# A change to a kernel

A Trainium2 kernel in raw Bass. Each change is traced through the code before it is run; then its result is given, and at the end why.

## The inputs

From the reference program:

~~~python
kernel_name = 'mk_audio_tower_d2_tok_audfeat512_r4_019aff'
~~~

The reference program's inputs, by name, type and shape:

~~~text
x: float32 [32, 500, 64]
L0_tok_weight: float32 [128, 192]
L0_tok_bias: float32 [1, 128]
L0_attn_theta_log: float32 [256]
L0_attn_nu_log: float32 [256]
L0_attn_gamma_log: float32 [256]
L0_attn_B_re: float32 [256, 128]
L0_attn_B_im: float32 [256, 128]
L0_attn_C_re: float32 [128, 256]
L0_attn_C_im: float32 [128, 256]
L0_attn_D: float32 [128, 128]
L0_ffn_gate_weight: float32 [16, 128]
L0_ffn_w1: float32 [16, 512, 128]
L0_ffn_w2: float32 [16, 128, 512]
L1_attn_Wq: float32 [128, 128]
L1_attn_Wk: float32 [128, 128]
L1_attn_Wv: float32 [128, 128]
L1_attn_Wo: float32 [128, 128]
L1_attn_idx_sample: int32 [38]
L1_ffn_w1: float32 [64, 128, 256]
L1_ffn_b1: float32 [64, 256]
L1_ffn_w2: float32 [64, 256, 128]
L1_ffn_b2: float32 [64, 128]
L1_ffn_router_w: float32 [128, 64]
L1_ffn_router_b: float32 [64]
~~~

## The kernel

This version passes the check below. Parts that the changes do not touch are left out, as marked.

~~~python
from contextlib import ExitStack
import concourse.bass as bass
from concourse import mybir
ALU = mybir.AluOpType
ACT = mybir.ActivationFunctionType
X = mybir.AxisListType.X
F32 = mybir.dt.float32
F16 = mybir.dt.float16
BF16 = mybir.dt.bfloat16
I32 = mybir.dt.int32
U32 = mybir.dt.uint32
B, L, D = 32, 166, 128
T = B * L
HALF = L // 2
NT = 2 * B
CH = 2 * L
NC = T // CH
# ... lines 18 to 21 left out
E0, FF0 = 16, 512
FC = FF0 // 128
E1, FF1, TOP1 = 64, 256, 42
HC = FF1 // 128
# ... lines 26 to 29 left out
GE, NG = 16, 4
TW, CW = 128, 384
NTW, NCW = 42, 14
TP = NTW * TW
WB = 896
NWB = TP // WB
LIFT = 16.0
ST = 384
NST = (2 * T + E0 * (ST - 1)) // ST
SHARE = 1.0 / 64
# ... lines 40 to 58 left out
    return nc.values_load_multi_w_load_instructions(cells, engines=[eng.engine], min_val=low, max_val=high)[1]
# ... lines 60 to 62 left out
    for _ in range(WARM):
        nc.tensor.matmul(k.bank[:, 7, :], k.sel[:, 0, :], k.sel[:, 0:4, :].rearrange("p a b -> p (a b)"), start=True, stop=True)
STEP = 4
LC = -(-L // STEP)
GB = 8
GC = GB * LC
NGR = B // GB
GTOK = GB * L
GT = -(-GTOK // TW)
KEPT = 3
PASSES = tuple((m, min(m + 3, GT)) for m in range(0, GT, 3))
TIMES = LC + STEP - 1
TABLE_ANGLE = 60
class RecurrenceTables:
    def __init__(self, nc, k, ctx):
        def sb(name, shape, dt=F32):
            return ctx.enter_context(nc.sbuf_tensor(f"lru_{name}", shape, dt))
# ... lines 80 to 94 left out
        self.w_out = sb("w_out", [128, STEP + 1, 2, 2, 128])
        self.b_turned = sb("b_turned", [128, 2, 3, 128])
        self.on_diag = sb("on_diag", [128, 2, 2, STEP, 128])
        self.w_in = sb("w_in", [128, 2, 2, STEP, 128])
# ... lines 99 to 110 left out
        self.done = k.semaphore("lru_tables_ready")
# ... lines 112 to 124 left out
    def pool_diagonals(self, pool, ident):
        pool.wait_ge(self.factors_made, 1)
        shape = [128, 2 * STEP, 128]
# ... lines 128 to 139 left out
    def act_turned_inputs(self, act):
        act.wait_ge(self.gammas, 1)
        act.wait_ge(self.b_product, 1)
        for p in range(2):
            turned = self.k.bank[:, 7, 2 * p * 128:(2 * p + 2) * 128]
            self.nc.scalar.activation(self.b_turned[:, p, 0:2].rearrange("p q d -> p (q d)"), turned, ACT.Copy,
                                      scale=self.par[:, 2, p:p + 1]).then_inc(self.done, 1)
# ... lines 147 to 151 left out
    def dve_tables(self, dve, made, count):
# ... lines 153 to 160 left out
        def exponential(out, x, cols):
# ... lines 162 to 168 left out
            src, dst = w[4], w[5]
            for c in (1.0 / 720, 1.0 / 120, 1.0 / 24, 1.0 / 6, 0.5, 1.0):
                step(v.scalar_tensor_tensor(dst, src, c, w[3], ALU.add, ALU.mult))
                src, dst = dst, src
# ... lines 173 to 216 left out
    def dve_out_tables(self, dve):
        v, work, w_out, w_cr, factor = self.nc.vector, self.work, self.w_out, self.w_cr, self.factor
# ... lines 219 to 232 left out
def constants_and_tokens(nc, k, x, w_tok, bias, tables):
    with ExitStack() as ctx:
        xs = ctx.enter_context(nc.sbuf_tensor("xs", [KT, 2, T], F32))
# ... lines 236 to 239 left out
        w_in = k.semaphore("tok_w_in")
# ... lines 241 to 244 left out
        made = k.semaphore("const_made")
        MADE = 8
        block = ctx.enter_context(nc.Block())
        @block.sync
        def _(sp):
            tables.sync_parameters(sp)
            sp.dma_start(wt[:], w_tok).then_inc(w_in, 16)
            sp.dma_start(bs[:], bias).then_inc(w_in, 16)
            for p in range(parts):
                cols = slice(p * per * CH, (p + 1) * per * CH)
                sp.dma_start(xs[:, :, cols], x[:, :, cols]).then_inc(x_in[p], 16)
                if p == 1:
                    tables.sync_weights(sp)
        @block.gpsimd
        def _(pool):
# ... lines 260 to 284 left out
        def _(pe):
            pe.wait_ge(w_in, 32)
            for p in range(parts):
                pe.wait_ge(x_in[p], 16)
                for cc in range(per):
                    c = p * per + cc
                    if c >= 4:
                        pe.wait_ge(h_ready, c - 3)
                    for q in range(2):
                        last = nc.tensor.matmul(k.bank[:, c % 4, 0:CH], wt[:, q, :], xs[:, q, c * CH:(c + 1) * CH],
                                                start=(q == 0), stop=(q == 1))
                    last.then_inc(prod, 1)
                if p == parts - 2:
                    pe.wait_ge(made, MADE)
                    tables.pe_turn_inputs(pe)
        @block.vector
        def _(dve):
            tables.dve_tables(dve, made, MADE)
        @block.scalar
        def _(act):
            act.wait_ge(w_in, 32)
            for c in range(NC):
                act.wait_ge(prod, c + 1)
                nc.scalar.activation(k.h[:, c * CH:(c + 1) * CH], k.bank[:, c % 4, 0:CH], ACT.Identity,
                                     bias=bs[:]).then_inc(h_ready, 1)
                if c == NC // 2:
                    tables.act_sines(act)
            tables.act_turned_inputs(act)
DEEP, AHEAD = 4, 3
class Statistics:
    def __init__(self, nc, k, ctx, name, width, tile, count, first, sq=None):
        self.nc, self.k = nc, k
        self.width, self.tile, self.count, self.first = width, tile, count, first
        self.per = width // tile
        self.tiles = count * self.per
        if sq is None:
            sq = ctx.enter_context(nc.sbuf_tensor(f"{name}_sq", [128, DEEP, width], F32))
        self.sq = sq
        self.st = ctx.enter_context(nc.sbuf_tensor(f"{name}_st", [tile, 4, self.tiles], F32))
        self.mean = k.semaphore(f"{name}_mean")
        self.centred = k.semaphore(f"{name}_centred")
        self.squared = k.semaphore(f"{name}_squared")
        self.var = k.semaphore(f"{name}_variance")
        self.root = k.semaphore(f"{name}_root")
        self.step = k.semaphore(f"{name}_step")
        self.ready = k.semaphore(f"{name}_rstd_ready")
# ... lines 331 to 419 left out
def norm_statistics(nc, k, name, table):
    with ExitStack() as ctx:
        stats = Statistics(nc, k, ctx, name, CH, HALF, NC, NC // 2)
        block = ctx.enter_context(nc.Block())
        @block.tensor
        def _(pe):
            stats.pe_most(pe)
            stats.pe_last(pe)
        @block.vector
        def _(dve):
            stats.dve_most(dve)
            stats.dve_begin(dve, 1)
            stats.dve_end(dve, 1)
        @block.scalar
        def _(act):
            stats.act_most(act, table)
            stats.act_root(act, 1)
# ... lines 437 to 440 left out
class Routing:
    def __init__(self, nc, k, ctx):
        def sb(name, shape, dt=F32):
            return ctx.enter_context(nc.sbuf_tensor(f"ro_{name}", shape, dt))
        self.nc, self.k = nc, k
        self.owner_i = sb("owner_i", [1, NST], I32)
        self.row_i = sb("row_i", [1, NST], I32)
        self.fill_i = sb("fill_i", [1, E0], I32)
        self.owned = sb("owned", [NST, 2, E0])
        self.sent = [k.semaphore(f"ro_rows_sent{p}") for p in range(2)]
        self.filled = k.semaphore("ro_ends_filled")
        self.rt = k.hc[0:E0, :]
    def begin(self, ctx, on_diag, work, va, room):
        nc, k = self.nc, self.k
        def sb(name, shape, dt=F32):
            return ctx.enter_context(nc.sbuf_tensor(f"ro_{name}", shape, dt))
        def sem(name):
            return k.semaphore(f"ro_{name}")
# ... lines 459 to 466 left out
        self.raw = room[:, cut:cut + 2 * GT * (128 + E0)].bitcast(F32).rearrange("p (n d) -> p n d", n=GT)
# ... lines 468 to 472 left out
        self.scale = sb("scale", [128, GT])
# ... lines 474 to 500 left out
        self.made = sem("made")
# ... lines 502 to 511 left out
        self.first = sem("rows_first")
# ... lines 513 to 520 left out
        self.kept = sem("weights_kept")
# ... lines 522 to 532 left out
    def token_bank(self, r, b):
        bank = (4 * r + b) % 2 if r < NGR - 1 else 2 + b
        m, end = PASSES[b]
# ... lines 536 to 576 left out
    def pe_products(self, pe, r, b, y_added, u_ready):
# ... lines 578 to 589 left out
        first, end = PASSES[b]
# ... lines 591 to 600 left out
    def pe_turn(self, pe, n):
# ... lines 602 to 605 left out
        first, end = PASSES[b]
# ... lines 607 to 614 left out
    def act_raw(self, act, r):
        sc = self.nc.scalar
        def keep(b):
            n = len(PASSES) * r + b
            first, end = PASSES[b]
# ... lines 620 to 623 left out
        def squares(b):
# ... lines 625 to 648 left out
    def act_keep(self, act, n):
        k, (r, b) = self.k, divmod(n, len(PASSES))
        first, end = PASSES[b]
# ... lines 652 to 672 left out
    def dve_choose(self, dve, r):
        v = self.nc.vector
        shape = [128, GT, E0]
# ... lines 676 to 686 left out
        v.scalar_tensor_tensor(self.mask[:].rearrange("p e n -> p n e"), self.left[:, :, 0:E0], CUT,
                               self.valid[:].unsqueeze(2).broadcast_to(shape), ALU.is_le, ALU.mult).then_inc(self.counted, 1)
# ... lines 689 to 697 left out
    def dve_place(self, dve, r):
        v, width = self.nc.vector, E0 * GT
        shape = [128, E0, GT]
# ... lines 701 to 722 left out
    def dve_tables(self, dve):
        v = self.nc.vector
        count, whole, ends, start, coef, share = (self.few[:, q] for q in range(6))
        rows, used = self.owner[:, 1], self.owner[:, 2]
        wide = [128, NST, E0 - 1]
# ... lines 728 to 746 left out
        self.link(dve, v.tensor_scalar(count, count, 1.0, None, ALU.max))
# ... lines 748 to 750 left out
        self.link(dve, v.reciprocal(share, count))
        v.tensor_tensor(self.owned[:, 0], self.owned[:, 0], share[0:NST], ALU.mult).then_inc(self.owned_made, 1)
BIG = float(1 << 20)
def recurrence(nc, k, tables, routing):
    a = k.a
    with ExitStack() as ctx:
        def sb(name, shape, dt=F32):
            return ctx.enter_context(nc.sbuf_tensor(f"lru_{name}", shape, dt))
        def sem(name):
            return k.semaphore(f"lru_{name}")
        w_out, w_in, lags, decay, b_turned, on_diag = (tables.w_out, tables.w_in, tables.lags, tables.decay, tables.b_turned,
                                                       tables.on_diag)
        PERG = NC // NGR
        UB = NGR
        diag = sb("diag", [128, 2, 4, HALF])
        ut = sb("ut", [128, UB, STEP, GC])
# ... lines 767 to 769 left out
        xc = sb("xc", [128, 2, GC])
        xsn = sb("xs", [128, 2, GC])
        state_of = sb("state", [128, 2, 2, 2, GB, LC + 1])
        piece = E0 * FF0 // NC
        room = k.weights[:, 1].rearrange("p a b -> p (a b)")
# ... lines 775 to 781 stand in the diff
        blank = sem("blank")
        in_product = sem("in_tables_product")
        lag_product = sem("lag_tables_product")
# ... lines 785 to 792 left out
        y_ready = sem("y_ready")
        y_added = sem("y_added")
        raw_in = [sem(f"w0_in{p}") for p in range(2)]
        w_high, w_wide = (sem(f"w0_{n}") for n in ("high", "wide"))
        block = ctx.enter_context(nc.Block())
        w0_first, w0_second = mixture.w0_parts
        @block.sync
        def _(sp):
            routing.sync_start(sp)
            for p in range(NC):
# ... lines 803 to 810 stand in the diff
            def diagonal(c):
                if c >= 2:
                    pool.wait_ge(spread, c - 1)
                g.tensor_tensor(diag[:, c % 2], k.ident[:, 0:HALF].unsqueeze(1).broadcast_to([128, 4, HALF]),
                                k.rstd[:, 4 * c:4 * c + 4].unsqueeze(2).broadcast_to([128, 4, HALF]),
                                ALU.mult).then_inc(diag_ready, 1)
            for c in range(2):
                diagonal(c)
            for c in range(2, NC):
                diagonal(c)
                if c == PERG + 1:
                    routing.pool_start(pool)
            for r in range(NGR):
                routing.pool_send(pool, r)
            mixture.pool_clear(pool)
        @block.scalar
        def _(act):
            sc = nc.scalar
            for p in range(2):
                act.wait_ge(in_product, p + 1)
                sc.activation(w_in[:, p].rearrange("p q m d -> p q (m d)"), k.bank[:, 2 + 2 * p:4 + 2 * p, :], ACT.Copy).then_inc(in_ready, 1)
            def widen(n):
                j, cols = n % 2, slice(n * piece, (n + 1) * piece)
                act.wait_ge(raw_in[j], 16 * (n // 2 + 1))
                sc.activation(w0_first[:, cols], wst[:, j, :], ACT.Copy).then_inc(w_high, 1)
                if n >= 2:
                    act.wait_ge(k.w0_split, n - 1)
                sc.activation(wide[:, j], wst[:, j, :], ACT.Copy, scale=1.0 / SHARE).then_inc(w_wide, 1)
            act.wait_ge(lag_product, 1)
            sc.activation(lags[:].rearrange("p j d -> p (j d)"), k.bank[:, 6, :], ACT.Copy).then_inc(lag_ready, 1)
# ... lines 841 to 853 left out
        def _(dve):
# ... lines 855 to 870 left out
            def state_part(g, p):
# ... lines 872 to 889 left out
                v.tensor_tensor(by_step(xc[:]), by_step(gs[:]), tab(cos, p), ALU.mult).then_inc(back, 1)
                v.tensor_tensor(by_step(xsn[:]), by_step(gs[:]), tab(sin, p), ALU.mult).then_inc(back, 1)
                dve.wait_ge(back, 2 * m + 2)
                if g >= 2:
                    dve.wait_ge(y_ready, STEP * (g - 1))
                for q, op in enumerate((ALU.subtract, ALU.add)):
                    v.tensor_tensor(state_of[:, g % 2, p, q, :, 1:], xc[:, q].rearrange("p (b s) -> p b s", b=GB),
                                    xsn[:, 1 - q].rearrange("p (b s) -> p b s", b=GB), op).then_inc(state, 1)
            def add(g, i):
                n = STEP * g + i
                steps = LC if i < L % STEP else LC - 1
                dve.wait_ge(y_ready, n + 1)
# ... lines 902 to 904 left out
            def split(n):
                cols = slice(n * piece, (n + 1) * piece)
                dve.wait_ge(w_high, n + 1)
                dve.wait_ge(w_wide, n + 1)
                v.scalar_tensor_tensor(w0_second[:, cols], w0_first[:, cols], 1.0 - 1.0 / SHARE, wide[:, n % 2], ALU.mult,
                                       ALU.add).then_inc(k.w0_split, 1)
            v.memset(ut[:], 0.0).then_inc(blank, 1)
            v.memset(state_of[:, :, :, :, :, 0:1], 0.0).then_inc(blank, 1)
# ... lines 913 to 953 left out
        def _(pe):
# ... lines 955 to 986 left out
            def output(g, i):
# ... lines 988 to 999 left out
                last.then_inc(y_ready, 1)
# ... lines 1001 to 1037 left out
            mixture.pe(pe)
class Normed:
    def __init__(self, nc, k, ctx, name, width=CH, tile=HALF):
        self.nc, self.k = nc, k
        self.width, self.tile, self.tiles = width, tile, width // tile
        self.diag = ctx.enter_context(nc.sbuf_tensor(f"{name}_diag", [128, 2, self.tiles, tile], F32))
        self.ut = ctx.enter_context(nc.sbuf_tensor(f"{name}_ut", [128, 2, width], F32))
        self.diag_ready = k.semaphore(f"{name}_diag_ready")
        self.spread = k.semaphore(f"{name}_rstd_spread")
        self.u_ready = k.semaphore(f"{name}_u_ready")
    def pool_diagonal(self, pool, c, j, stats):
        k, shape = self.k, [128, self.tiles, self.tile]
        pool.wait_ge(stats.ready, stats.part_of(c) + 1)
        pool.wait_ge(self.spread, c + 1)
        self.nc.gpsimd.tensor_tensor(
            self.diag[:, j], k.ident[:, 0:self.tile].unsqueeze(1).broadcast_to(shape),
            k.rstd[:, bass.ts(c, self.tiles)].unsqueeze(2).broadcast_to(shape), ALU.mult).then_inc(self.diag_ready, 1)
# ... lines 1055 to 1060 left out
    def dve_apply(self, dve, c, j):
        dve.wait_ge(self.spread, c + 3)
        self.nc.vector.tensor_tensor(self.ut[:, j, :], self.k.hc[:, bass.ts(c, self.width)], self.k.bank[:, j, 0:self.width],
                                     ALU.mult).then_inc(self.u_ready, 1)
# ... lines 1065 to 1071 stand in the diff
    def dve_sets(self, n):
        return n - n // self.BY_ACT
    def wait_summed(self, eng, n):
        if self.act_sums(n):
# ... lines 1076 to 1082 stand in the diff
        states = state_of.rearrange("p a b c d e -> p (a b c d e)")
        self.hsum = states[:, 0:FC * E0 * E0].rearrange("p (f x) -> p f x", f=FC)
# ... lines 1085 to 1091 stand in the diff
        self.silu = sem("silu_ready")
        self.summed = sem("silu_summed")
        self.parts_turned = sem("tile_sums_turned")
        self.parts_kept = sem("tile_sums_kept")
        self.by_expert = sem("expert_sums")
        self.gathered = sem("expert_gathered")
        self.y_ready = sem("y_ready")
        self.y_kept = sem("y_kept")
        self.out = sem("out_ready")
# ... lines 1101 to 1108 stand in the diff
        return self.span(c).stop - self.span(c).start
    def set_banks(self, j):
# ... lines 1111 to 1122 stand in the diff
            rows += load_rows(self.nc, sp, routing.row_i[0:1, first:min(first + 16, NST)], 0, SPARE)
        sp.wait_ge(routing.filled, 16 * (E0 + 1))
        for q, groups in enumerate((1, NGR - 1)):
            sp.wait_ge(routing.sent[q], 16 * 2 * groups * GT)
        for j in range(NST):
# ... lines 1128 to 1135 stand in the diff
        g.memset(self.ym[:], 0.0).then_inc(self.cleared, 1)
    def act(self, act):
        load_table(self.nc, self.k, 1, ACT.Silu)
# ... lines 1139 to 1148 left out
    def dve(self, dve):
# ... lines 1150 to 1159 left out
        v.tensor_copy(self.hsum[:, :, 0:E0 * E0:E0 + 1], k.bank[:, 1, 0:FC * E0].rearrange("p (f e) -> p f e", f=FC)).then_inc(self.gathered, 1)
        dve.wait_ge(self.y_ready, 1)
# ... lines 1162 to 1165 left out
    def pe(self, pe):
        t, k, routing = self.nc.tensor, self.k, self.routing
        FP, PARTS, SETS, RING = self.FP, self.PARTS, self.SETS, self.RING
        pe.wait_ge(k.w0_split, NC)
        pe.wait_ge(routing.slots, NGR)
        pe.wait_ge(routing.kept, NGR * len(PASSES))
        pe.wait_ge(routing.owners, 1)
        for j in range(NST):
# ... lines 1174 to 1176 left out
            pe.wait_ge(self.x_in[j % RING], 16 * (j // RING + 1))
            for f in range(FC):
# ... lines 1179 to 1181 left out
                for m in range(2):
                    last = t.matmul(self.set_banks(n)[:, f % FP], self.w0_parts[m][:, bass.ds(expert * FF0 + f * 128, 128)],
                                    self.xt[:, j % RING, m], start=(m == 0), stop=(m == 1))
                if f % FP == FP - 1:
                    last.then_inc(self.up, 1)
        pe.wait_ge(k.w2_in, 16 * 4)
        pe.wait_ge(self.silu, PARTS * NST)
        pe.wait_ge(self.summed, self.dve_sets(PARTS * NST))
        for f in range(FC):
# ... lines 1191 to 1194 left out
        for f in range(FC):
            last = t.matmul(k.bank[:, 1, f * E0:(f + 1) * E0], self.part_t[:, f * 128:(f + 1) * 128], routing.owned[:, 0], start=True, stop=True)
        last.then_inc(self.by_expert, 1)
# ... lines 1198 to 1204 stand in the diff
        for c in range(NCW):
            if c >= 4:
                pe.wait_ge(self.added, c - 3)
            t.matmul(k.bank[:, c % 4, 0:self.size(c)], self.ym[:], k.hc[:, self.span(c)], start=True, stop=True).then_inc(self.out, 1)
class Choice:
    def __init__(self, nc, k, ctx):
        def sb(name, shape, dt=F32):
            return ctx.enter_context(nc.sbuf_tensor(f"ch_{name}", shape, dt))
        self.nc, self.k = nc, k
        self.cand = sb("cand", [128, L + 8])
        self.best = sb("best", [128, 8])
        self.chosen = sb("chosen", [128, L])
        self.count = sb("count", [128, L])
        self.rank = sb("rank", [128, 2, L], BF16)
        self.rank_t = sb("rank_t", [HALF, 2, 2 * 128])
        self.measures = k.semaphore("ch_measures_turned")
        self.step = k.semaphore("ch_step")
        self.counted = k.semaphore("ch_counted")
        self.turned = k.semaphore("ch_counts_turned")
        self.kept = k.semaphore("ch_counts_kept")
        self.n = 0
# ... lines 1226 to 1229 left out
    def pe_measures(self, pe, g, m_all, cols):
# ... lines 1231 to 1246 left out
    def dve_number(self, dve, g):
# ... lines 1248 to 1253 left out
        v.tensor_tensor(self.count[:], self.count[:], self.chosen[:], ALU.mult).then_inc(self.counted, 1)
        dve.wait_ge(self.counted, g + 1)
        v.tensor_copy(self.rank[:, g], self.count[:]).then_inc(self.kept, 1)
# ... lines 1257 to 1262 left out
    def dve_keep(self, dve, g, cols):
        dve.wait_ge(self.turned, g + 1)
        self.nc.vector.tensor_copy(self.rank_t[:, :, g * 128:(g + 1) * 128],
                                   self.k.bank[0:HALF, 6, cols:cols + 256].rearrange("p (a b) -> p a b", a=2)).then_inc(self.kept, 1)
def sparse_attention(nc, k, spent):
    a = k.a
    with ExitStack() as ctx:
        def sb(name, shape, dt=F32):
            return ctx.enter_context(nc.sbuf_tensor(f"at_{name}", shape, dt))
        def sem(name):
            return k.semaphore(f"at_{name}")
        GR = HG * NU
        q_all = k.weights[0:HALF, 1].bitcast(F32).rearrange("p a b -> p (a b)").rearrange("p (n d) -> p n d", n=NT)
        kt_all = k.hc
        v_all = sb("v_all", [HALF, NT, 128])
# ... lines 1278 to 1281 left out
        uline = sb("uline", [HALF, NU])
# ... lines 1283 to 1286 left out
        made = sem("made")
        step = sem("choose_step")
        step_pe = sem("choose_product")
# ... lines 1290 to 1297 stand in the diff
            kx = sb1("kx", [HALF, 2, 4, 128])
            idx = sb1("idx", [HALF, NS], I32)
            pos = sb1("pos", [HALF, 3, NS])
            line = sb1("line", [HALF, 2])
            pick = sb1("pick", [HALF, 2, NS + 1])
            ksm = sb1("ksm", [128, 2, NH, NS + 1])
            peak = sb1("peak", [HALF, 2, NH])
            m_all = sb1("m_all", [HALF, 2, 2 * 128])
# ... lines 1306 to 1318 left out
            block = first.enter_context(nc.Block())
            def exists(c):
                return not isinstance(c, int) or 0 <= c < NC
            def chunks(eng, work):
                for c in range(2):
                    work(c, c)
                with eng.Fori(1, NC // 2 - 1) as i:
                    for j in range(2):
                        work(2 * i + j, j)
                for c in range(NC - 2, NC):
                    work(c, c % 2)
            SPLIT, CHOICE_COLS = NC // 2, 128
            TAKE, COUNT = SPLIT + 1, NC - 2
            def score_bank(j, q):
                return k.bank[0:HALF, 7 if q % 2 else 1 - j, 0:NH * (NS + 1)]
            @block.sync
            def _(sp):
                sp.dma_start(idx[:], a["idx"].partition_broadcast(HALF)).then_inc(small_in, 16)
# ... lines 1337 to 1355 stand in the diff
                g.memset(hmt[:], 1.0).then_inc(made, 1)
                g.memset(expand[:], 0.0).then_inc(made, 1)
                pool.wait_ge(made, 4)
# ... lines 1359 to 1369 left out
            @block.scalar
            def _(act):
                def work(c, j):
                    act.wait_ge(qt_ready, c + 1)
                    if exists(c - 2):
                        act.wait_ge(sc_ready, 4 * (c - 1))
                    nc.scalar.activation(qt[:, j], k.bank[:, 2, 0:CH], ACT.Copy).then_inc(q_copied, 1)
                    act.wait_ge(kt_ready, c + 1)
                    nc.scalar.activation(kt_all[:, chunk(c)], k.bank[:, 3, 0:CH], ACT.Copy).then_inc(kt_copied, 1)
                    if exists(c - 2):
                        act.wait_ge(ks_ready, 2 * (c - 1))
                    for q in range(4):
                        act.wait_ge(tok_ready, 4 * c + q + 1)
                        for m, dst in enumerate((q_all[:, bass.ds(4 * c + q, 1), :].rearrange("p a b -> p (a b)"),
                                                 v_all[:, bass.ds(4 * c + q, 1), :].rearrange("p a b -> p (a b)"),
# ... lines 1385 to 1390 stand in the diff
                act.wait_ge(step_pe, 1)
                nc.scalar.activation(v_mean[:], k.bank[:, 2, 0:B], ACT.Copy, scale=1.0 / L)
            @block.vector
            def _(dve):
# ... lines 1395 to 1418 left out
                stats.dve_most(dve, places)
                def normed(c, j):
# ... lines 1421 to 1425 left out
                    v.tensor_reduce(u_sum[:, bass.ts(c, 2)], ut[:, j].rearrange("p (b l) -> p b l", b=2), X,
                                    ALU.add).then_inc(u_summed, 1)
                def work(c, j):
# ... lines 1429 to 1434 left out
                    if isinstance(c, int) and c == TAKE:
                        choice.dve_take(dve, 0, CHOICE_COLS)
                    if isinstance(c, int) and c == COUNT:
                        choice.dve_keep(dve, 0, CHOICE_COLS)
                    for q in range(4):
# ... lines 1440 to 1443 left out
                        dve.wait_ge(sc_ready, m + 1)
                        v.tensor_reduce(peak[:, q % 2], sc[:, :, 0:NS], X, ALU.max).then_inc(peaked, 1)
# ... lines 1446 to 1451 stand in the diff
                            choice.dve_number(dve, 0)
                normed(0, 0)
                normed(1, 1)
                stats.dve_begin(dve, 1)
                stats.dve_end(dve, 1)
# ... lines 1457 to 1461 left out
                for c in range(SPLIT, NC):
                    work(c, c % 2)
            @block.tensor
            def _(pe):
                t = nc.tensor
                def query(c, j):
# ... lines 1468 to 1470 left out
                    t.matmul(k.bank[:, 2, 0:CH], w_qk[:, 0], ut[:, j], start=True, stop=True).then_inc(qt_ready, 1)
                def key(c, j):
                    if exists(c - 1):
                        pe.wait_ge(kt_copied, c)
                    t.matmul(k.bank[:, 3, 0:CH], w_qk[:, 2], ut[:, j], start=True, stop=True).then_inc(kt_ready, 1)
# ... lines 1476 to 1495 left out
                def work(c, j):
# ... lines 1497 to 1504 left out
                    if isinstance(c, int) and c == COUNT + 1:
                        pe.wait_ge(choice.kept, 2)
# ... lines 1507 to 1535 left out
                pe.wait_ge(u_summed, NC)
                pe.wait_ge(q_copied, NC)
# ... lines 1538 to 1541 left out
def attend(nc, k, q_all, kt_all, v_all, v_mean, w_o, hmu, choice, expand, uline, urow, hmt):
    with ExitStack() as ctx:
        def sb(name, shape, dt=F32):
            return ctx.enter_context(nc.sbuf_tensor(f"att_{name}", shape, dt))
        def sem(name):
            return k.semaphore(f"att_{name}")
# ... lines 1548 to 1580 left out
        block = ctx.enter_context(nc.Block())
# ... lines 1582 to 1585 left out
                for x in range(U):
                    step(U * i + x, x)
        def exists(b):
# ... lines 1589 to 1598 stand in the diff
            def exponentials(b, x):
                if not exists(b):
                    return
# ... lines 1602 to 1607 left out
            def turned_copy(b, x):
# ... lines 1609 to 1613 left out
                s.activation(pt[:, x % 2].rearrange("p a b -> p (a b)"), k.bank[0:HALF, 3, 0:4 * GR], ACT.Copy).then_inc(pt_ready, 1)
# ... lines 1615 to 1621 left out
            def step(b, x):
                if exists(b):
                    if exists(b - 2):
                        act.wait_ge(gathered, b - 1)
                    s.activation(qs[:, x % 2], q_all[:, bass.ts(b, 2), :], ACT.Copy).then_inc(staged, 1)
# ... lines 1627 to 1635 left out
        def _(dve):
# ... lines 1637 to 1644 left out
            def one_hots(b, x):
# ... lines 1646 to 1654 left out
                for half in range(2):
                    v.tensor_tensor(oh[:, x % 2, half].rearrange("p (h u) -> p h u", h=NH),
                                    rank_t[:, half, bass.ts(b, NH)].unsqueeze(2).broadcast_to([HALF, NH, NU]),
                                    uline[:].unsqueeze(1).broadcast_to([HALF, NH, NU]), ALU.is_equal).then_inc(onehot, 1)
# ... lines 1659 to 1718 left out
        def _(pe):
# ... lines 1720 to 1807 left out
            pe.wait_ge(choice.kept, 3)
# ... lines 1809 to 1815 left out
                values(b - 2, b - 2)
                scatter(b - 2, b - 2)
                turn(b - 1, b - 1)
# ... lines 1819 to 1825 stand in the diff
            return ctx.enter_context(nc.sbuf_tensor(f"ew_{name}", shape, dt))
        self.nc, self.k = nc, k
        self.raw = sb("raw", [128, 2, PIECE])
        self.left = sb("left", [128, PIECE])
        self.made = sb("made", [128, 2, 2, PIECE], F16)
        self.raw_in = [k.semaphore(f"ew_raw_in{p}") for p in range(2)]
        self.rounded = k.semaphore("ew_rounded")
        self.raw_read = k.semaphore("ew_raw_read")
        self.widened = k.semaphore("ew_widened")
        self.split = k.semaphore("ew_split")
    def place(self, n):
        mat, cols = n % GROUP // PIECES, slice(n % PIECES * PIECE, (n % PIECES + 1) * PIECE)
        if n < GROUP:
            return self.k.weights[:, 0, 2 * mat:2 * mat + 2, cols]
        return self.made[:, n % 2]
    def sync_load(self, sp, n):
        src = self.k.a["e_w1"] if n % GROUP < PIECES else self.k.a["e_w2"]
        if n >= 2:
            sp.wait_ge(self.raw_read, n - 1)
        first = n // GROUP * GE * HC * 128 + n % PIECES * PIECE
        sp.dma_start(self.raw[:, n % 2, :], src[:, first:first + PIECE]).then_inc(self.raw_in[n % 2], 16)
    def sync_keep(self, sp, n):
        if n < GROUP:
            return
# ... lines 1850 to 1864 stand in the diff
            raw, left, out = self.raw[:, n % 2, :], self.left[:], self.place(n)
            pool.wait_ge(self.raw_in[n % 2], 16 * (n // 2 + 1))
            if n - 2 >= GROUP:
                pool.wait_ge(self.k.kept_out[n % 2], 16 * ((n - GROUP) // 2))
            g.tensor_copy(out[:, 0], raw).then_inc(self.rounded, 1)
            pool.wait_ge(self.rounded, n + 1)
            if n:
                pool.wait_ge(self.split, n)
            g.tensor_tensor(left, raw, out[:, 0], ALU.subtract).then_inc(self.raw_read, 1)
            pool.wait_ge(self.raw_read, n + 1)
# ... lines 1875 to 1880 stand in the diff
        def sb(name, shape, dt=F32):
            return ctx.enter_context(nc.sbuf_tensor(f"m1_{name}", shape, dt))
        def sem(name):
            return k.semaphore(f"m1_{name}")
# ... lines 1885 to 1889 left out
        PARTS_Y = ((0, 4), (4, TB))
# ... lines 1891 to 1893 left out
        ut = norm.ut
        router = sb("router", [128, E1])
        rb = sb("rb", [128, E1])
        b1 = sb("b1", [128, E1, HC])
        b2 = sb("b2", [E1, 128])
        u_first = sb("u_first", [128, TP], F16)
        u_second = sb("u_second", [128, TP], F16)
# ... lines 1901 to 1911 left out
        squares = h0[:].rearrange("p a b c -> p (a b c)").bitcast(F32)[:, 0:DEEP * CW].rearrange("p (n c) -> p n c", n=DEEP)
        stats = Statistics(nc, k, ctx, "n4", CW, TW, NCW, 6, squares)
# ... lines 1914 to 1930 left out
        up = [sem(f"up{c}") for c in range(HC)]
        gelu = [sem(f"gelu{c}") for c in range(HC)]
        first_of = [sem(f"hidden_first{c}") for c in range(HC)]
        second_of = [sem(f"hidden_second{c}") for c in range(HC)]
        passed_pool = sem("pool_passed")
        y_ready = [sem(f"y_ready{q}") for q in range(2)]
# ... lines 1937 to 1941 left out
        block = ctx.enter_context(nc.Block())
# ... lines 1943 to 1953 left out
        def _(sp):
            for dst, src in ((router[:], a["router"]), (rb[:], a["router_b"].partition_broadcast(128)), (b1[:], a["e_b1"]),
                             (b2[:], a["e_b2"])):
                sp.dma_start(dst, src).then_inc(small_in, 16)
            def weights(grp):
                if grp >= 2:
                    sp.wait_ge(y_ready[1], (grp - 1) * NWB * GE + KEEP)
                for m in range(4):
                    sp.dma_start(k.weights[:, grp % 2, m], k.kept[grp - 1, :, m]).then_inc(group_in, 16)
            def store(tb):
                cols = slice(tb * WB, min((tb + 1) * WB, T))
                sp.wait_ge(h_added, tb + 1)
                sp.dma_start(out[:, cols], k.h[:, cols]).then_inc(stored, 16)
            for grp in range(1, NG):
                weights(grp)
            for tb in range(NWB):
                store(tb)
            sp.wait_ge(stored, 16 * NWB)
        @block.gpsimd
        def _(pool):
# ... lines 1974 to 1977 left out
            def u_lows(c):
                pool.wait_ge(u_high, c + 1)
                g.tensor_tensor(u_second[:, span(c)], ut[:, c % 2], u_first[:, span(c)], ALU.subtract).then_inc(u_low, 1)
# ... lines 1981 to 2004 left out
        def _(act):
# ... lines 2006 to 2063 left out
        def _(dve):
# ... lines 2065 to 2157 left out
        def _(pe):
# ... lines 2159 to 2209 left out
            def down_of(grp, tb, e, q):
                it = number(grp, tb, e)
                start, end = PARTS_Y[q]
# ... lines 2213 to 2279 left out
def audio_tower(nc, a, out):
    k = Kernel()
    k.a = a
    with ExitStack() as ctx:
        def sb(name, shape, dt=F32):
            return ctx.enter_context(nc.sbuf_tensor(name, shape, dt))
        early = []
        def semaphore(name):
            early.append(nc.alloc_semaphore(name=name))
            return early[-1]
        k.semaphore = lambda name: ctx.enter_context(nc.semaphore(name))
        k.bank = ctx.enter_context(nc.psum_tensor("bank", [128, 8, 512], F32))
# ... lines 2292 to 2300 left out
        k.weights = sb("weights", [128, 2, 4, GE * HC * 128], F16)
        k.w0_split = k.semaphore("w0_split")
        k.w2_in = k.semaphore("w0_down_in")
        k.slots = nc.dram_tensor("expert_slots", (SPARE + ST, 2 * 128), F16, kind="Internal").ap()
        k.kept = nc.dram_tensor("expert_factors", (NG - 1, 128, 4, GE * HC * 128), F16, kind="Internal").ap()
        k.comb = nc.dram_tensor("expert_shares", (E1, TP), F32, kind="Internal").ap()
        k.kept_out = [k.semaphore(f"expert_factors_out{p}") for p in range(2)]
# ... lines 2308 to 2359 left out
~~~

## The check

Each version is built for the chip and then run in the instruction-level simulator with its race detector on. The run must end, and the outputs must be finite and agree with the reference within bounds. A version can fail by a data race, a semaphore race, a deadlock, NaN or inf, wrong values, a read of memory that it has not written, or a refusal by the build. The simulator fills memory that was never written with NaN and refuses most reads of bytes that still belong to an earlier tile.

## Change 1, to the kernel above

~~~diff
--- before.py
+++ after.py
@@ -775,7 +775,7 @@
         raw_room, room = room[:, 8 * piece:], room[:, 0:8 * piece].bitcast(F32).rearrange("p (a b c) -> p a b c", a=2, b=2)
         wst, wide = room[:, 0], room[:, 1]
         routing.begin(ctx, on_diag[:], tables.work[:], va[:], raw_room)
-        mixture = FirstMixture(nc, k, routing, ut[:], state_of[:], xc[:], xsn[:])
+        mixture = FirstMixture(nc, k, routing, w_in[:], w_out[:], ut[:], state_of[:], xc[:], xsn[:])
         diag_ready = sem("diag_ready")
         spread = sem("rstd_spread")
         u_ready = sem("u_ready")
@@ -803,8 +803,9 @@
                 if p >= 2:
                     sp.wait_ge(w_wide, p - 1)
                 sp.dma_start(wst[:, p % 2, :], a["w1"][:, p * piece:(p + 1) * piece]).then_inc(raw_in[p % 2], 16)
+            mixture.sync_second(sp, y_ready)
             routing.sync_fill(sp)
-            mixture.sync(sp, y_ready)
+            mixture.sync(sp)
         @block.gpsimd
         def _(pool):
             g = nc.gpsimd
@@ -1065,7 +1066,6 @@
 class FirstMixture:
     RING, SETS, PARTS = 8, 4, 2
     FP = FC // PARTS
-    W2_AT = (3, 8, 13)
     BY_ACT = 6
     def act_sums(self, n):
         return n % self.BY_ACT == self.BY_ACT - 1
@@ -1076,7 +1076,7 @@
             eng.wait_ge(self.silu, n + 1)
         else:
             eng.wait_ge(self.summed, self.dve_sets(n + 1))
-    def __init__(self, nc, k, routing, ut, state_of, xc, xsn):
+    def __init__(self, nc, k, routing, w_in, w_out, ut, state_of, xc, xsn):
         def sem(name):
             return k.semaphore(f"m0_{name}")
         self.nc, self.k, self.routing = nc, k, routing
@@ -1085,7 +1085,6 @@
         self.ym = states[:, FC * E0 * E0:FC * E0 * E0 + 128]
         self.part = xc.rearrange("p q c -> p (q c)")[:, 0:NST * FC].rearrange("p (n f) -> p n f", f=FC)
         self.part_t = xsn.rearrange("p q c -> p (q c)")[0:NST, 0:FC * 128]
-        self.xt = ut.rearrange("p g i c -> p (g i c)")[:, 0:self.RING * ST].bitcast(F16).rearrange("p (n m t) -> p n m t", n=self.RING, m=2)
         self.cleared = sem("outputs_cleared")
         self.x_in = [sem(f"x_in{p}") for p in range(self.RING)]
         self.up = sem("up_ready")
@@ -1101,8 +1100,12 @@
         self.added = sem("out_added")
         w0 = k.weights[:, 0].rearrange("p a b -> p (a b)")
         self.w0_parts = w0[:, 0:E0 * FF0], w0[:, E0 * FF0:]
-        k.w0_down = k.weights[:, 1].bitcast(F32).rearrange("p a b -> p (a b)")
-        self.w2 = k.w0_down.rearrange("p (e f d) -> p e f d", e=E0, f=FC)
+        quarter = E0 * FC * 128 // 4
+        flat_ut = ut.rearrange("p g i c -> p (g i c)")
+        homes = (k.weights[:, 1].bitcast(F32).rearrange("p a b -> p (a b)")[:, 0:quarter], w_in.rearrange("p a b c d -> p (a b c d)"),
+                 w_out.rearrange("p a b c d -> p (a b c d)")[:, 0:quarter], flat_ut[:, self.RING * ST:self.RING * ST + quarter])
+        self.xt = flat_ut[:, 0:self.RING * ST].bitcast(F16).rearrange("p (n m t) -> p n m t", n=self.RING, m=2)
+        self.w2 = [home.rearrange("p (e f d) -> p e f d", e=E0 // 4, f=FC) for home in homes]
     def span(self, c):
         return slice(c * CW, min((c + 1) * CW, T))
     def size(self, c):
@@ -1111,12 +1114,14 @@
         return self.k.bank[:, self.FP * (j % self.SETS):self.FP * (j % self.SETS) + self.FP, 0:ST]
     def sync_down(self, sp, q):
         es = slice(q * E0 // 4, (q + 1) * E0 // 4)
-        sp.dma_start(self.w2[:, es], self.k.a["w2"][:, es]).then_inc(self.k.w2_in, 16)
-    def sync(self, sp, outputs_made):
+        sp.dma_start(self.w2[q], self.k.a["w2"][:, es]).then_inc(self.k.w2_in, 16)
+    def sync_second(self, sp, outputs_made):
+        sp.wait_ge(outputs_made, NC)
+        sp.wait_ge(self.k.w0_split, NC)
+        for q in range(4):
+            self.sync_down(sp, q)
+    def sync(self, sp):
         k, routing = self.k, self.routing
-        sp.wait_ge(outputs_made, NC)
-        sp.wait_ge(k.w0_split, NC)
-        self.sync_down(sp, 0)
         sp.wait_ge(routing.rows_made, 1)
         rows = []
         for first in range(0, NST, 16):
@@ -1128,8 +1133,6 @@
             if j >= self.RING:
                 sp.wait_ge(self.up, self.PARTS * (j - self.RING + 1))
             sp.dma_start_transpose(self.xt[:, j % self.RING], k.slots[bass.ds(rows[j], ST), :]).then_inc(self.x_in[j % self.RING], 16)
-            if j in self.W2_AT:
-                self.sync_down(sp, 1 + self.W2_AT.index(j))
     def pool_clear(self, pool):
         g = self.nc.gpsimd
         g.memset(self.hsum[:], 0.0).then_inc(self.cleared, 1)
@@ -1198,7 +1201,7 @@
         pe.wait_ge(self.gathered, 1)
         for f in range(FC):
             for x in range(E0):
-                last = t.matmul(k.bank[0:E0, 7, 0:128], self.hsum[:, f, x * E0:(x + 1) * E0], self.w2[:, x, f, :],
+                last = t.matmul(k.bank[0:E0, 7, 0:128], self.hsum[:, f, x * E0:(x + 1) * E0], self.w2[x // 4][:, x % 4, f, :],
                                 start=(x == 0 and f == 0), stop=(x == E0 - 1 and f == FC - 1))
         last.then_inc(self.y_ready, 1)
         pe.wait_ge(self.y_kept, 1)
@@ -1290,8 +1293,10 @@
         with ExitStack() as first:
             def sb1(name, shape, dt=F32):
                 return first.enter_context(nc.sbuf_tensor(f"at_{name}", shape, dt))
+            k.late_weights = LateWeights(nc, k, first)
             norm = Normed(nc, k, first, "at")
-            stats = Statistics(nc, k, first, "n3", CH, HALF, NC, NC // 2)
+            squares = k.late_weights.room[:, 0:DEEP * CH].rearrange("p (n c) -> p n c", n=DEEP)
+            stats = Statistics(nc, k, first, "n3", CH, HALF, NC, NC // 2, squares)
             ut = norm.ut
             w_qk = sb1("w_qk", [128, 3, 128])
             qt = sb1("qt", [128, 2, CH])
@@ -1337,19 +1342,31 @@
                 for q, name in enumerate(("wq", "wv", "wk")):
                     sp.dma_start(w_qk[:, q], a[name]).then_inc(small_in, 16)
                 sp.dma_start(w_o[:], a["wo"]).then_inc(small_in, 16)
-                k.expert_weights.sync_pieces(sp, *PIECES_SAMPLE)
+                k.expert_weights.sync_load(sp, 0)
+                k.expert_weights.sync_load(sp, 1)
+                sp.wait_ge(stats.var, NC + DEEP)
+                k.late_weights.sync_load(sp, 0)
+                k.late_weights.sync_load(sp, 1)
+                for n in range(2 * GROUP):
+                    for s in range(2):
+                        k.late_weights.sync_load(sp, 2 * n + 2 + s)
+                        k.late_weights.sync_keep(sp, 2 * n + s)
+                    if n:
+                        k.expert_weights.sync_keep(sp, n - 1)
+                    if 1 <= n < 2 * GROUP - 1:
+                        k.expert_weights.sync_load(sp, n + 1)
+                k.expert_weights.sync_keep(sp, 2 * GROUP - 1)
             @block.gpsimd
             def _(pool):
                 g = nc.gpsimd
                 nc.clear_and_free_semaphores(spent)
                 g.iota(line[:], [[HALF, 2]], base=0, channel_multiplier=1,
                        allow_small_or_imprecise_dtypes=True).then_inc(made, 1)
-                first, end = PIECES_SAMPLE
                 for c in range(NC):
                     norm.pool_diagonal(pool, c, c % 2, stats)
                     if c:
-                        k.expert_weights.pool_pieces(pool, first + c - 1, first + c)
-                k.expert_weights.pool_pieces(pool, first + NC - 1, end)
+                        k.expert_weights.pool_pieces(pool, c - 1, c)
+                k.expert_weights.pool_pieces(pool, NC - 1, NC)
                 g.iota(uline[:], [[1, NU]], base=1, channel_multiplier=0, allow_small_or_imprecise_dtypes=True)
                 g.iota(urow[:, 0:1], [[0, 1]], base=0, channel_multiplier=1,
                        allow_small_or_imprecise_dtypes=True).then_inc(made, 1)
@@ -1385,6 +1402,8 @@
                                                  kx[:, j, q])):
                             last = nc.scalar.activation(dst, k.bank[0:HALF, 4 + q % 2, m * 128:(m + 1) * 128], ACT.Copy)
                         last.then_inc(kx_copied, 1)
+                        if q % 2:
+                            k.late_weights.act_piece(act, c, q // 2)
                 stats.act_most(act, 5)
                 stats.act_root(act, 1)
                 chunks(act, work)
@@ -1446,6 +1465,8 @@
                         dve.wait_ge(peaked, m + 1)
                         v.tensor_tensor(m_all[:, q % 2, bass.ds((2 * c + q // 2) * NH, NH)], peak[:, q % 2],
                                         sc[:, :, NS:NS + 1].rearrange("p a b -> p (a b)"), ALU.subtract).then_inc(measured, 1)
+                        if q % 2:
+                            k.late_weights.dve_piece(dve, c, q // 2)
                         if isinstance(c, int) and TAKE <= c <= TAKE + NU // 8 and q == 1:
                             choice.dve_round(dve, c - TAKE == NU // 8)
                         if isinstance(c, int) and c == COUNT - 1 and q == 3:
@@ -1589,10 +1610,8 @@
             return not isinstance(b, int) or 0 <= b < B
         @block.sync
         def _(sp):
-            k.expert_weights.sync_pieces(sp, *PIECES_ATTEND)
-        @block.gpsimd
-        def _(pool):
-            k.expert_weights.pool_pieces(pool, *PIECES_ATTEND)
+            k.expert_weights.sync_kept(sp)
+            k.late_weights.sync_kept(sp)
         @block.scalar
         def _(act):
             s = nc.scalar
@@ -1819,7 +1838,8 @@
 PIECES = 4
 PIECE = GE * HC * 128 // PIECES
 GROUP = 2 * PIECES
-PIECES_SAMPLE, PIECES_ATTEND = (0, 2 * GROUP), (2 * GROUP, NG * GROUP)
+HALF_PIECE = PIECE // 2
+PIECES_POOL, PIECES_LATE = (0, 2 * GROUP), (2 * GROUP, NG * GROUP)
 class ExpertWeights:
     def __init__(self, nc, k, ctx):
         def sb(name, shape, dt=F32):
@@ -1850,15 +1870,9 @@
         mat, cols = n % GROUP // PIECES, slice(n % PIECES * PIECE, (n % PIECES + 1) * PIECE)
         sp.wait_ge(self.split, n + 1)
         sp.dma_start(self.k.kept[n // GROUP - 1, :, 2 * mat:2 * mat + 2, cols], self.made[:, n % 2]).then_inc(self.k.kept_out[n % 2], 16)
-    def sync_pieces(self, sp, first, end):
-        self.sync_load(sp, first)
-        for n in range(first, end):
-            if n + 1 < end:
-                self.sync_load(sp, n + 1)
-            self.sync_keep(sp, n)
-        if end == NG * GROUP:
-            for p in range(2):
-                sp.wait_ge(self.k.kept_out[p], 16 * (NG - 1) * GROUP // 2)
+    def sync_kept(self, sp):
+        for p in range(2):
+            sp.wait_ge(self.k.kept_out[p], 16 * GROUP // 2)
     def pool_pieces(self, pool, first, end):
         g = self.nc.gpsimd
         for n in range(first, end):
@@ -1875,6 +1889,54 @@
             g.tensor_scalar(left, left, 1.0 / SHARE, 1.0, ALU.mult, ALU.mult).then_inc(self.widened, 1)
             pool.wait_ge(self.widened, n + 1)
             g.tensor_tensor(out[:, 1], left, out[:, 0], ALU.add).then_inc(self.split, 1)
+class LateWeights:
+    def __init__(self, nc, k, ctx):
+        def sb(name, shape, dt=F32):
+            return ctx.enter_context(nc.sbuf_tensor(f"lw_{name}", shape, dt))
+        self.nc, self.k = nc, k
+        self.room = sb("room", [128, 5 * HALF_PIECE])
+        self.raw = self.room[:, 0:2 * HALF_PIECE].rearrange("p (j n) -> p j n", j=2)
+        self.wide = self.room[:, 2 * HALF_PIECE:3 * HALF_PIECE]
+        self.made = self.room[:, 3 * HALF_PIECE:].bitcast(F16).rearrange("p (j q n) -> p j q n", j=2, q=2)
+        self.raw_in = [k.semaphore(f"lw_raw_in{p}") for p in range(2)]
+        self.kept_out = [k.semaphore(f"lw_kept_out{p}") for p in range(2)]
+        self.rounded = k.semaphore("lw_rounded")
+        self.raw_read = k.semaphore("lw_raw_read")
+        self.split = k.semaphore("lw_split")
+        self.first, self.end = PIECES_LATE
+        self.count = 2 * (self.end - self.first)
+    def sync_load(self, sp, i):
+        if i >= self.count:
+            return
+        n = self.first + i // 2
+        src = self.k.a["e_w1"] if n % GROUP < PIECES else self.k.a["e_w2"]
+        if i >= 2:
+            sp.wait_ge(self.raw_read, i - 1)
+        first = n // GROUP * GE * HC * 128 + n % PIECES * PIECE + i % 2 * HALF_PIECE
+        sp.dma_start(self.raw[:, i % 2, :], src[:, first:first + HALF_PIECE]).then_inc(self.raw_in[i % 2], 16)
+    def sync_keep(self, sp, i):
+        n = self.first + i // 2
+        start = n % PIECES * PIECE + i % 2 * HALF_PIECE
+        mat, cols = n % GROUP // PIECES, slice(start, start + HALF_PIECE)
+        sp.wait_ge(self.split, i + 1)
+        sp.dma_start(self.k.kept[n // GROUP - 1, :, 2 * mat:2 * mat + 2, cols], self.made[:, i % 2]).then_inc(self.kept_out[i % 2], 16)
+    def sync_kept(self, sp):
+        for p in range(2):
+            sp.wait_ge(self.kept_out[p], 16 * self.count // 2)
+    def act_piece(self, act, c, s):
+        follows = not isinstance(c, int) or c
+        act.wait_ge(self.raw_in[s], 16 * c + 16)
+        if follows:
+            act.wait_ge(self.kept_out[s], 16 * c)
+        self.nc.scalar.activation(self.made[:, s, 0], self.raw[:, s], ACT.Copy).then_inc(self.rounded, 1)
+        if s or follows:
+            act.wait_ge(self.split, 2 * c + s)
+        self.nc.scalar.activation(self.wide, self.raw[:, s], ACT.Copy, scale=1.0 / SHARE).then_inc(self.raw_read, 1)
+    def dve_piece(self, dve, c, s):
+        dve.wait_ge(self.rounded, 2 * c + s + 1)
+        dve.wait_ge(self.raw_read, 2 * c + s + 1)
+        self.nc.vector.scalar_tensor_tensor(self.made[:, s, 1], self.made[:, s, 0], 1.0 - 1.0 / SHARE, self.wide, ALU.mult,
+                                            ALU.add).then_inc(self.split, 1)
 def second_mixture(nc, k, out):
     a = k.a
     with ExitStack() as ctx:
~~~

### Trace

1. The diff in order.
 - `FirstMixture` also takes `w_in[:]` and `w_out[:]`. `mixture.sync_second` precedes `routing.sync_fill`.
 - `W2_AT` goes. The down weights get four homes: `k.weights[:,1]`, `w_in`, `w_out` and the tail of `ut`. `self.w2` becomes a list, indexed `[x // 4][:, x % 4, f, :]`.
 - `LateWeights` is allocated in `first`, and its `room` lends `squares` to statistics "n3".
 - The SP stream of the sampling block interleaves two piece streams. Pool does pieces 0..15; ACT and DVE get `act_piece` and `dve_piece`.
 - In `attend`, SP only waits, and its Pool stream goes.
 - `sync_pieces` is replaced by `sync_kept`.

2. Sizes. `NWB` and `TP` give 5376 padded tokens. B=32 fits: T=5312, NC=16, NGR=4, NST=16752//384=43, GC=336. `quarter` = 16*4*128/4 = 2048 floats.
 - `w_in` is 2*2*4*128 = 2048, exact.
 - `w_out` is 5*2*2*128 = 2560, cut to 2048.
 - `ut` is 4*4*336 = 5376. `xt` takes 0:3072 and the fourth home 3072:5120, so they are disjoint and fit.
 - Home 0 is bytes 0:8192 of `weights[:,1]`, exactly `wst` and `wide` (8*512 fp16). `raw_room` begins after it.

3. Are old readers of these homes finished? `sp.wait_ge(outputs_made, NC)` asks 16, and `y_ready` counts STEP*NGR = 16. PE matmuls complete in program order, so state products from `w_in` and outputs from `w_out` and `ut` precede the last increment. `wide` is read by `split`, and `w0_split` at 16 covers it. Any routing read of `ut` would stand in left-out lines. No printed line makes one.

4. Can the earlier SP wait block `sync_fill`? The raw loads feeding `widen` are already issued. `y_ready` has no printed dependence on `filled`, and the fill lines are left out. Four `sync_down` calls raise `w2_in` to 64, and PE waits `16 * 4`, the full total. x=0,3,4,15 map to (0,0),(0,3),(1,0),(3,3), agreeing with `es`.

5. `LateWeights`: HALF_PIECE = 512, so `room` is 2560 floats. `raw` takes 0:1024, `wide` 1024:1536, `made` 1536:2560 (2048 fp16 = 2*2*512). `squares` takes 0:1328, over `raw` and part of `wide`. Its first overwrite is the late load, after `sp.wait_ge(stats.var, NC + DEEP)`. Whether `var` begins with DEEP credits is in left-out lines. `spread` shows the same credit style (`c + 1`, `c + 3`). ACT and DVE write `wide` and `made` only after that load, through `raw_in`. Growth is 10240-5312 = 4928 bytes in scope `first`; the total cannot be formed.

6. Late counts, piece i=2c+s.
 - i=0: ACT waits `raw_in[0]` 16, rounds, then writes `wide` (`raw_read` 1). DVE waits `rounded` 1 and `raw_read` 1, so `split` becomes 1.
 - i=1: ACT waits `split` 1 before overwriting `wide`.
 - i=2: load 2 waited `raw_read` 1, and ACT waits `raw_in[0]` 32, `kept_out[0]` 16 and `split` 2.
 - i=17 (c=8, s=1): 144, 128, 17.
 - i=31: 256, 240, 31.
 Each slot has its own DMA semaphore, and a next transfer starts only after the previous full count was seen. ACT is strict FIFO, so `raw_read` also covers the rounding read.

7. SP order. Late loads at n=15 ask for 32 and 33, and both return at `if i >= self.count`. Expert loads 0 and 1, then 2..15 at n=1..14. Keeps follow at n-1, and 15 comes last. Does Pool starve? Diagonal n+2 needs expert pieces through n. Piece n is loaded by iteration n-1, and its `kept_out` need, keep n-2, is issued in iteration n-1. With two `ut` slots no deeper lookahead is visible, so nothing closes a cycle.

8. Does ACT at (c, q=1) cycle with DVE at (c-1, q=3)? DVE needs `sc_ready` 4c. The copies of q=0 and q=1 have already been signalled through `kx_copied` before the piece, so PE can produce tokens 2 and 3 and go on. PE's `work` body is left out, so its exact order is not checked. The printed waits show no cycle.

9. Operands: the ACT and DVE pieces are SBUF only, with fp16 outputs in SBUF, and all start at partition 0. Both store views pair [128,2,512] with [128,2,512]. Addresses: i=31 is n=31, `kept[2]`, mats 2:4, cols 3584:4096, in bounds. Totals in `sync_kept`: expert pieces 8..15 give 4 per parity, 64 = 16*8//2. Late pieces give 16 per parity, 256 = 16*32//2.

10. Lifetimes. The old keeps read `ExpertWeights.made`, whose object serves both the sampling and the attend phases. The late keeps read `self.made` inside `room`, entered by `LateWeights(nc, k, first)`. What waits for those reads before `first` closes? The last ACT waits are `kept_out[0]` and `kept_out[1]` at 240, so keeps 0..29 are covered. Keeps 30 and 31 are issued at SP n=15, after `split` 31 and 32. SP then issues expert keep 15 and its stream ends. No printed wait on 256 stands in the sampling block.

11. The wait on 256 is `k.late_weights.sync_kept(sp)`, inside `attend`'s own SP stream, in a block opened after `attend` has allocated its `att_` tensors. `attend` gets only `q_all`, `kt_all`, `v_all` and similar long-lived operands, so `first`, which holds the `sb1` temporaries, is most plausibly closed by then and its bytes offered again. `room` is the first allocation of `first`, so `made`, at bytes 6144:10240 of it, lies low in the reused range. ACT's `s.activation(qs[:, x % 2], ...)`, its `pt` copies and DVE's one-hots write new tensors, and no printed line makes them wait on SP's `kept_out`.

12. Could the block's end order it? A barrier of engines shows that SP issued the DMA, not that its bytes were read. The Trainium skill's DMA page gives only the completion semaphore as the ordering a kernel author has. So keeps 30 and 31 can still be reading `made` while an `att_` tensor is written there. The exact tensor depends on left-out allocations.

13. Weighing. The recurrence homes and late-piece counts close. Residual doubts are the credits in `var`, PE's hidden order and the space total. The strongest finding is the unordered overlap between the last late keeps, reading freed `made`, and the first writes of attention into the reused bytes. The forecast is a data race reported at the start of `attend`.

Verdict before the run: it fails with a data race (chance of passing: 36 in 100).

### Result

The version failed with a data race.

~~~text
RaceCondition: Single-core race (core 0)
WRITE(att_qs) without proper synchronization with prior op READ(lw_room) that updates lw_kept_out1 to 256, but this WRITE only waited on lw_kept_out1 >= 240. The prior op is SDMA packets on HWDGE queue of SP (qSPDynamicHW) engines 0,1,2,3,4,5,6,7,8,9,10,11,12,13,14,15 (#185 on engine 0).
Prior Instruction I-7009 :  SP DMACopy wait:S[lw_split]>=32 out=[dt.float16@expert_factors_set+4206080:[[16384, 128], [4096, 2], [1, 512]]] in=[dt.float16@lw_room_set+4096:[[5120, 128], [512, 2], [1, 512]]] queue=qSPDynamicHW mode=Copy oob_is_err=True cce_op=AluOpType.bypass single_packet=False ant_dge_precooked=True  update:S[lw_kept_out1]+=16
Current Instruction I-9146 : ACT Activation out=[dt.float32@att_qs_set:[[512, 83], [1, 256]]] in=[dt.float32@weights_set+8192:[[16384, 83], [1, 256]], 0, 1, 0] func=ActivationFunctionType.Copy  update:S[att_q_staged]++1
~~~

## Trying a fix

Steps 10 to 12 found it: keep 31, I-7009, still reads `lw_room` when ACT's I-9146 writes `att_qs`; 240 is ACT's wait and 256 the update. SP must wait for the full counts before the sampling block closes, which covers every engine and both slots.

~~~diff
--- before.py
+++ after.py
@@ -1357,4 +1357,5 @@
                         k.expert_weights.sync_load(sp, n + 1)
                 k.expert_weights.sync_keep(sp, 2 * GROUP - 1)
+                k.late_weights.sync_kept(sp)
             @block.gpsimd
             def _(pool):
@@ -1612,5 +1613,4 @@
         def _(sp):
             k.expert_weights.sync_kept(sp)
-            k.late_weights.sync_kept(sp)
         @block.scalar
         def _(act):
~~~

With 256 seen on both late semaphores before SP leaves the block, its closing barrier likely orders every later write into `room`. All 32 keeps precede the wait in SP order, so it should not deadlock. SP's later loads of `k.kept` also follow it. The expert wait stays in `attend`, whose buffer likely outlives `first`. The remaining risk is a hidden fault in attention or the second mixture; passing is likely. Chance of passing: 88 in 100.

The patched version passed the check.

The run confirms that SP's wait for both full late counts, placed before the sampling block closes, removes the race; the patched version was not run on a chip. It cures the fault. The start of `attend` can no longer overlap the last late stores. The removed wait in `attend` was not tested alone. The scope of the expert buffer was guessed from left-out lines, as the forecast's "likely" says.

## Why change 1 failed

By the Trainium skill's DMA page, only the full completion count shows that a DMA is done. The end of the sampling block did not show that: the message finds ACT's write ordered only after 240. Before the change the deferred wait was sound for the expert pieces, because their `made` also served `attend`. On a chip (not run) no printed wait holds ACT back until keep 31 has read its bytes, so stored factors could be corrupted.

The trace in hindsight. The forecast before the run was right, and steps 10 to 12 decided it. Recounted, their figures stand, and so does step 9's kept offset, which gives the message's 4206080. Two slips do not touch the verdict: step 9 calls the outputs of the pieces fp16, but `wide` is fp32, and step 10 leaves out expert keep 14, which SP issues between late keep 31 and expert keep 15.

Step 11 rested on a guess that `first` is closed and its bytes reused; the message settles it by naming `att_qs` over `lw_room`. Step 5's `var` credits, step 8's PE order and step 3's possible routing readers of `ut` rested on left-out lines. The patched version, which shares those lines, passed the check.

To carry over. When a change puts a DMA source buffer in a narrower scope, check that the full completion count of its last transfers is awaited before the scope's bytes are reused, not only in one engine's stream of the next phase.
